# A change to a kernel

A Trainium2 kernel in Tile for eight cores. Each change is traced through the code before it is run; then its result is given, and at the end why.

## The inputs

From the reference program:

~~~python
kernel_name = 'mk_seq_preln_d1_jaxref_r4_321969'
~~~

The reference program's inputs, by name, type and shape, before any split over the cores:

~~~text
L0_attn_x: bfloat16 [1, 2048, 512]
L0_attn_Wq: bfloat16 [2048, 512]
L0_attn_Wk: bfloat16 [512, 512]
L0_attn_Wv: bfloat16 [512, 512]
L0_attn_Wo: bfloat16 [512, 2048]
L0_ffn_w_cls: bfloat16 [64, 512]
L0_ffn_bias: bfloat16 [64]
L0_ffn_w_gate_up: bfloat16 [32, 512, 512]
L0_ffn_w_down: bfloat16 [32, 256, 512]
~~~

## The kernel

This version passes the check below. Lines that stand in the diff are not repeated here, as marked.

~~~python
import numpy as np
import ml_dtypes
import concourse.bass as bass
from concourse import mybir
from concourse.kernels.custom_comms.mesh import (
    tile_mesh_allgather_device,
    tile_mesh_alltoall_device,
)
BF = mybir.dt.bfloat16
F32 = mybir.dt.float32
I32 = mybir.dt.int32
U32 = mybir.dt.uint32
AF = mybir.ActivationFunctionType
OP = mybir.AluOpType
AX = mybir.AxisListType
G8 = [list(range(8))]
KV = ("core_a", "core_b")
ALL = ("core_a", "core_b", "hbm")
S, D, HD = 2048, 512, 128
# ... lines 20 to 25 stand in the diff
        "L0_attn_Wk": (KV, None),
        "L0_attn_Wv": (KV, None),
        "L0_attn_Wo": (None, KV),
        "L0_ffn_w_gate_up": (ALL, None, None),
        "L0_ffn_w_down": (ALL, None, None),
    }
def bc(ap, axis, n):
    shape = list(ap.shape)
    shape[axis] = n
    return ap.broadcast_to(shape)
def _tables():
    inv = 1.0 / 10000.0 ** (np.arange(0, HD, 2, dtype=np.float32) / HD)
    t = np.arange(S, dtype=np.float32)
    fr = np.outer(t, inv).astype(np.float32)
    emb = np.concatenate([fr, fr], -1)
    cs = np.stack([np.cos(emb).T, np.sin(emb).T], 1)
    cs = cs.reshape(HD, 2, 2, HALF).transpose(2, 0, 1, 3)
    return np.ascontiguousarray(cs).astype(ml_dtypes.bfloat16)
def _consts():
    k = np.arange(128)
    ident = np.eye(128)
    rot = np.zeros((128, 128))
    for m in range(64):
        rot[m + 64, m] = -1.0
        rot[m, m + 64] = 1.0
# ... lines 51 to 74 stand in the diff
    hm_d = nc.inline_tensor(hm, name="half_tab")
    pid_s = SY.partition_id()
    pid_v = V.partition_id()
    with tc.tile_pool(name="sb", bufs=1) as sb, \
# ... lines 79 to 95 stand in the diff
        A.dma_start(out=wn[:, 2:6, :], in_=ins["L0_attn_Wq"][:, :].rearrange("(n p) d -> p n d", p=128))
        cs = sb.tile([128, 2, HALF], BF, name="cs")
        SY.dma_start(out=cs[:], in_=cs_d[bass.ds(pid_s % 2, 1)].rearrange("o d c t -> (o d) c t"))
        hm_t = sb.tile([128, 1], F32, name="hm_t")
        SY.dma_start(out=hm_t[:], in_=hm_d[bass.ds(pid_s, 1)].rearrange("o p f -> (o p) f"))
        won = sb.tile([128, 4, D], BF, name="won")
# ... lines 102 to 112 stand in the diff
        P.memset(zero[:], 0.0)
        acc = dr.tile([3072, D], BF, name="acc")
        accv = acc[:].rearrange("(n p) d -> p n d", p=128)
        for e in range(4):
            SY.dma_start(out=wgu[:, e], in_=ins["L0_ffn_w_gate_up"][e].rearrange("(k p) f -> p k f", p=128))
            SY.dma_start(out=wdn[:, e], in_=ins["L0_ffn_w_down"][e].rearrange("(k p) f -> p k f", p=128))
        for j in range(4):
            SY.dma_start(out=accv[:, j * 4:j * 4 + 4, :], in_=zero[:])
        ident = cst[:, 0:128]
        rot = cst[:, 128:256]
# ... lines 123 to 387 stand in the diff
                for f in range(2):
                    for k in range(4):
# ... lines 390 to 419 stand in the diff
~~~

## The check

Each version is built for the chip and then run in the instruction-level simulator with its race detector on. The run must end, and the outputs must be finite and agree with the reference within bounds. A version can fail by a data race, a semaphore race, a deadlock, NaN or inf, wrong values, a read of memory that it has not written, or a refusal by the build. The simulator fills memory that was never written with NaN and refuses most reads of bytes that still belong to an earlier tile. Tile gives a tile its slot at its first write; tiles of one tag take their slots in the order in which the code first writes them, while other ready work may be reordered; a deadlock over slots is found when the kernel is built.

## Change 1, to the kernel above

~~~diff
--- before.py
+++ after.py
@@ -20,6 +20,8 @@
 HALF = 1024
 NT = 8
 VE = 132
+XE = 544
+PE_ = 640
 def input_shard_spec():
     return {
         "L0_attn_Wq": (KV, None),
@@ -51,24 +53,27 @@
     caus = (k[None, :] >= k[:, None]).astype(np.float64)
     strict = (k[:, None] < k[None, :]).astype(np.float64)
     ones = np.ones((128, 128))
-    i32 = np.tile(np.arange(32)[None], (128, 1))
+    i32 = np.tile(np.repeat(np.arange(32), 4)[None], (128, 1))
     i8 = np.tile(np.arange(8)[None], (128, 1))
-    jj = np.tile(np.arange(16)[None], (128, 1))
-    c = np.concatenate([ident, rot, caus, strict, ones, i32, i8, jj], 1)
+    jj = np.tile(np.arange(16)[None] + 1, (128, 1))
+    pick = (k[:, None] // 4 == np.arange(32)[None]).astype(np.float64)
+    diag = np.tile((k[:, None] % 4 == np.arange(4)[None]).astype(np.float64), (1, 16))
+    c = np.concatenate([ident, rot, caus, strict, ones, i32, i8, jj, pick, diag], 1)
     return c.astype(ml_dtypes.bfloat16)
 def kernel(tc, ins, outs):
     nc = tc.nc
     V, A, P, T, SY = nc.vector, nc.scalar, nc.gpsimd, nc.tensor, nc.sync
     x = ins["L0_attn_x"][0]
     out = outs[0][0]
-    cst_d = nc.inline_tensor(_consts(), name="cst_tab")
+    cst_np = _consts()
+    cst_d = nc.inline_tensor(cst_np, name="cst_tab")
     cs_d = nc.inline_tensor(_tables(), name="rope_tab")
     f32c = np.zeros((128, 16), np.float32)
     f32c[:, 0] = np.arange(128)
     f32c[:, 1] = 1e-5
-    f32c[:, 2] = -0.5
+    f32c[:, 2] = 1e-6
     for c in range(8):
-        f32c[:, 8 + c] = 2048 + c * 128 + np.arange(128)
+        f32c[:, 8 + c] = 2048 + c * 128 + np.arange(128) + 128
     fc_d = nc.inline_tensor(f32c, name="f32_tab")
     hm = np.zeros((8, 128, 1), np.float32)
     hm[1::2] = 1.0
@@ -79,17 +84,21 @@
             tc.tile_pool(name="wk", bufs=2) as wk, \
             tc.tile_pool(name="dr", bufs=1, space=bass.MemoryType.DRAM) as dr, \
             tc.tile_pool(name="ps", bufs=1, space=bass.MemoryType.PSUM) as ps:
-        def bank(dtype=F32, tag="mm", bufs=3, shape=None):
-            n = 512 if dtype == F32 else 1024
-            return ps.tile(shape or [128, n], dtype, tag=tag, bufs=bufs, name=tag)
+        def bank(dtype=F32, shape=None):
+            if dtype == F32:
+                return ps.tile(shape or [128, 512], dtype, tag="mm", bufs=6, name="mm")
+            return ps.tile(shape or [128, 1024], dtype, tag="tr", bufs=2, name="tr")
+        def work(shape, dtype, name, bufs=3):
+            return wk.tile(shape, dtype, name=name, bufs=bufs)
+        A.preload_act_table_set("natural_log_exp_and_others")
         xt = sb.tile([128, NT, D], BF, name="xt")
         xh = x[bass.ds((pid_s % 2) * HALF, HALF), :].rearrange("(n p) d -> p n d", p=128)
-        cst = sb.tile([128, 5 * 128 + 56], BF, name="cst")
-        SY.dma_start(out=xt[:, 0:2, :], in_=xh[:, 0:2, :])
-        A.dma_start(out=cst[:], in_=cst_d[:, :])
-        SY.dma_start(out=xt[:, 2:8, :], in_=xh[:, 2:8, :])
+        cst = sb.tile([128, cst_np.shape[1]], BF, name="cst")
         fc = sb.tile([128, 16], F32, name="fc")
         A.dma_start(out=fc[:], in_=fc_d[:, :])
+        A.dma_start(out=cst[:], in_=cst_d[:, :])
+        for b in range(4):
+            SY.dma_start(out=xt[:, 2 * b:2 * b + 2, :], in_=xh[:, 2 * b:2 * b + 2, :])
         wn = sb.tile([128, 6, D], BF, name="wn")
         A.dma_start(out=wn[:, 0, :], in_=ins["L0_attn_Wk"][:, :])
         A.dma_start(out=wn[:, 1, :], in_=ins["L0_attn_Wv"][:, :])
@@ -102,11 +111,11 @@
         SY.dma_start(out=won[:], in_=ins["L0_attn_Wo"][:, :].rearrange("(n p) d -> p n d", p=128))
         wcn = sb.tile([64, D], BF, name="wcn")
         SY.dma_start(out=wcn[:], in_=ins["L0_ffn_w_cls"][:, :])
+        xo = sb.tile([128, 2, D], BF, name="xo")
+        for hh in range(2):
+            SY.dma_start(out=xo[:, hh, :], in_=x[bass.ds(pid_s * 128 + hh * HALF, 128), :])
         biasb = sb.tile([128, 64], BF, name="biasb")
         SY.dma_start(out=biasb[:], in_=bc(ins["L0_ffn_bias"][:].unsqueeze(0), 0, 128))
-        xo = sb.tile([128, 2, D], BF, name="xo")
-        for hh in range(2):
-            SY.dma_start(out=xo[:, hh, :], in_=x[bass.ds(pid_s * 128 + hh * HALF, 128), :])
         wgu = sb.tile([128, 4, 4, D], BF, name="wgu")
         wdn = sb.tile([128, 4, 2, D], BF, name="wdn")
         zero = sb.tile([128, 4, D], BF, name="zero")
@@ -123,265 +132,324 @@
         caus = cst[:, 256:384]
         strict = cst[:, 384:512]
         ones = cst[:, 512:640]
-        io32 = cst[:, 640:672]
-        io8 = cst[:, 672:680]
-        io16 = cst[:, 680:696]
-        identf = sb.tile([128, 128], F32, name="identf")
-        V.tensor_copy(identf[:], ident)
+        io32 = cst[:, 640:768]
+        io8 = cst[:, 768:776]
+        io16 = cst[:, 776:792]
+        pick = cst[:, 792:824]
+        diag = cst[:, 824:888].rearrange("p (c e) -> p c e", e=4)
         wT = sb.tile([128, 6, 4, 128], BF, name="wT")
-        for r in range(6):
-            pt = bank(BF, "tr", 2, [128, 4, 128])
+        def wtrans(r):
+            pt = bank(BF, [128, 4, 128])
             for k in range(4):
                 T.transpose(pt[:, k, :], wn[:, r, k * 128:(k + 1) * 128], ident)
             A.copy(wT[:, r], pt[:])
-        xnT = sb.tile([128, 4, HALF], BF, name="xnT")
-        def rstd_of(mv, n, tag):
-            ve = wk.tile([128, n], F32, name="ve" + tag)
-            rs = wk.tile([128, n], F32, name="rs" + tag)
-            P.tensor_scalar(ve[:], mv[:, :, 1], 1e-5, None, op0=OP.add)
-            P.tensor_tensor(rs[:], ve[:], bc(fc[:, 2:3], 1, n), op=OP.pow)
-            return rs
-        for b in range(4):
-            st = wk.tile([128, 2, 6], F32, name="st")
-            mv = wk.tile([128, 2, 2], F32, name="mv")
+        arena = sb.tile([128, 9, HALF], BF, name="arena")
+        xnT = arena[:, 0:4, :]
+        def ln1(b):
+            st = work([128, 2, 6], F32, "st", 2)
+            mv = work([128, 2, 2], F32, "mv", 2)
             for i in range(2):
                 V.bn_stats(st[:, i, :], xt[:, 2 * b + i, :])
                 V.bn_aggr(mv[:, i, :], st[:, i, :])
-            rs = rstd_of(mv, 2, "1")
+            rs = work([128, 2], F32, "rs", 2)
+            lv = work([128, 2], F32, "lv", 2)
+            A.activation(lv[:], mv[:, :, 1], AF.Ln, bias=fc[:, 1:2])
+            A.activation(rs[:], lv[:], AF.Exp, scale=-0.5)
             for i in range(2):
                 t = 2 * b + i
-                xn = wk.tile([128, D], BF, name="xn")
+                xn = work([128, D], BF, "xn")
                 V.tensor_scalar(xn[:], xt[:, t, :], mv[:, i, 0:1], rs[:, i:i + 1], op0=OP.subtract, op1=OP.mult)
-                pt = bank(BF, "tr", 2, [128, 4, 128])
+                pt = bank(BF, [128, 4, 128])
                 for k in range(4):
                     T.transpose(pt[:, k, :], xn[:, k * 128:(k + 1) * 128], ident)
-                (V.tensor_copy if t % 2 == 0 else A.copy)(xnT[:, :, t * 128:(t + 1) * 128], pt[:])
-        fT = sb.tile([128, 5, HALF], BF, name="fT")
+                A.copy(xnT[:, :, t * 128:(t + 1) * 128], pt[:])
+        fT = arena[:, 4:9, :]
         def proj(row, slot, hf):
             pq = bank()
             tok = slice(hf * 512, hf * 512 + 512)
             for k in range(4):
                 T.matmul(pq[:], lhsT=wT[:, row, k, :], rhs=xnT[:, k, tok], start=k == 0, stop=k == 3)
-            qb = wk.tile([128, 512], BF, name="qb")
+            qb = work([128, 512], BF, "qb")
             A.copy(qb[:], pq[:])
-            qc = wk.tile([128, 512], BF, name="qc")
-            qs = wk.tile([128, 512], BF, name="qs")
+            qc = work([128, 512], BF, "qc")
+            qs = work([128, 512], BF, "qs")
             V.tensor_tensor(qc[:], qb[:], cs[:, 0, tok], op=OP.mult)
             P.tensor_tensor(qs[:], qb[:], cs[:, 1, tok], op=OP.mult)
             pr = bank()
             T.matmul(pr[:], lhsT=ident, rhs=qc[:], start=True, stop=False)
             T.matmul(pr[:], lhsT=rot, rhs=qs[:], start=False, stop=True)
-            r = wk.tile([128, 512], BF, name="rr")
+            r = work([128, 512], BF, "rr")
             A.activation(r[:], pr[:], AF.Relu, scale=-1.0)
-            e = wk.tile([128, 512], BF, name="ee")
+            e = work([128, 512], BF, "ee")
             A.activation(e[:], r[:], AF.Exp, scale=-1.0)
             V.scalar_tensor_tensor(fT[:, slot, tok], pr[:], 1.0, e[:], op0=OP.add, op1=OP.max)
-        for hf in range(2):
-            proj(0, 0, hf)
         ve = sb.tile([128, NT, VE], BF, name="vext")
-        V.memset(ve[:, :, 128:VE], 1.0)
+        P.memset(ve[:, :, 128:VE], 1.0)
         kf = sb.tile([128, NT, 128], BF, name="kf")
-        for b in range(2):
+        pre = sb.tile([128, NT + 1, VE], F32, name="pre")
+        P.memset(pre[:, 0, :], 0.0)
+        def vproj(b):
             pv = bank(shape=[128, 4, 128])
             for i in range(4):
                 t = 4 * b + i
                 for k in range(4):
                     T.matmul(pv[:, i, :], lhsT=xnT[:, k, t * 128:(t + 1) * 128], rhs=wT[:, 1, k, :], start=k == 0, stop=k == 3)
             A.copy(ve[:, 4 * b:4 * b + 4, 0:128], pv[:])
-            pt = bank(BF, "tr", 2, [128, 4, 128])
+        def kstate(b):
+            pt = bank(BF, [128, 4, 128])
             for i in range(4):
                 t = 4 * b + i
                 T.transpose(pt[:, i, :], fT[:, 0, t * 128:(t + 1) * 128], ident)
             V.tensor_copy(kf[:, 4 * b:4 * b + 4, :], pt[:])
-        pre = sb.tile([128, NT + 1, VE], F32, name="pre")
-        V.memset(pre[:, 0, :], 0.0)
-        for c0 in range(0, NT, 3):
-            dl = bank(shape=[128, 3, VE])
-            for t in range(c0, min(c0 + 3, NT)):
-                T.matmul(dl[:, t - c0, :], lhsT=kf[:, t, :], rhs=ve[:, t, :], start=True, stop=True)
-                V.tensor_tensor(pre[:, t + 1, :], dl[:, t - c0, :], pre[:, t, :], op=OP.add)
+            for c0 in range(4 * b, 4 * b + 4, 2):
+                dl = bank(shape=[128, 2, VE])
+                for t in range(c0, c0 + 2):
+                    T.matmul(dl[:, t - c0, :], lhsT=kf[:, t, :], rhs=ve[:, t, :], start=True, stop=True)
+                for t in range(c0, c0 + 2):
+                    V.tensor_tensor(pre[:, t + 1, :], dl[:, t - c0, :], pre[:, t, :], op=OP.add)
+        wtrans(0)
+        ln1(0)
+        ln1(1)
+        wtrans(1)
+        proj(0, 0, 0)
+        ln1(2)
+        ln1(3)
+        vproj(0)
+        proj(0, 0, 1)
+        kstate(0)
+        vproj(1)
+        wtrans(2)
+        kstate(1)
         st_mine = sb.tile([128, VE], BF, name="st_mine")
         V.tensor_copy(st_mine[:], pre[:, NT, :])
         st_all = sb.tile([128, 8, VE], BF, name="st_all")
         tile_mesh_allgather_device(tc, st_all[:], st_mine[:], "R P F -> S P R F", replica_groups=G8)
         for h in range(4):
-            for hf in range(2):
-                proj(2 + h, 1 + h, hf)
+            if h:
+                wtrans(2 + h)
+            proj(2 + h, 1 + h, 0)
         woT = sb.tile([128, 4, D], BF, name="woT")
         for h in range(4):
-            pt = bank(BF, "tr", 2, [128, 4, 128])
+            pt = bank(BF, [128, 4, 128])
             for o in range(4):
                 T.transpose(pt[:, o, :], won[:, o, h * 128:(h + 1) * 128], ident)
             A.copy(woT[:, h, :].rearrange("p (o c) -> p o c", o=4), pt[:])
-        wcT = sb.tile([128, 4, 64], F32, name="wcT")
-        pt = bank(BF, "tr", 2, [128, 4, 64])
+        wcT = sb.tile([128, 4, 64], BF, name="wcT")
+        pt = bank(BF, [128, 4, 64])
         for k in range(4):
             T.transpose(pt[:, k, :], wcn[:, k * 128:(k + 1) * 128], ident[0:64, 0:64])
-        A.copy(wcT[:], pt[:])
+        V.tensor_copy(wcT[:], pt[:])
+        wwc = sb.tile([128, 4, 64], BF, name="wwc")
+        pw = bank(shape=[128, 5, 64])
+        for h in range(4):
+            for o in range(4):
+                T.matmul(pw[:, h, :], lhsT=won[:, o, h * 128:(h + 1) * 128], rhs=wcT[:, o, :], start=o == 0, stop=o == 3)
+        for k in range(4):
+            T.matmul(pw[:, 4, :], lhsT=ones, rhs=wcT[:, k, :], start=k == 0, stop=k == 3)
+        V.tensor_copy(wwc[:], pw[:, 0:4, :])
+        rwc = sb.tile([128, 64], F32, name="rwc")
+        V.tensor_copy(rwc[:], pw[:, 4, :])
         sinit = sb.tile([128, VE], BF, name="sinit")
         sview = st_all[:].rearrange("p (g h) f -> p g h f", h=2)
         V.tensor_scalar(sinit[:], sview[:, bass.ds(pid_v // 2, 1), 0, :].rearrange("p o f -> p (o f)"), hm_t[:], None, op0=OP.mult)
         scb = sb.tile([128, NT, VE], BF, name="scb")
-        V.tensor_tensor(scb[:], pre[:, 0:NT, :], bc(sinit[:].unsqueeze(1), 1, NT), op=OP.add)
-        part = sb.tile([128, NT, D], BF, name="part")
-        for c in range(NT):
+        for c in range(0, NT, 2):
+            V.tensor_tensor(scb[:, c:c + 2, :], pre[:, c:c + 2, :], bc(sinit[:].unsqueeze(1), 1, 2), op=OP.add)
+        partw = sb.tile([128, NT, PE_ // 2], I32, name="part")
+        partb, partf = partw[:].bitcast(BF), partw[:].bitcast(F32)
+        pms, ots = {}, {}
+        def score(c):
             tok = slice(c * 128, (c + 1) * 128)
-            sc = scb[:, c, :]
             pscore = bank(shape=[128, 4, 128])
             T.matmul(pscore[:], lhsT=fT[:, 0, tok], rhs=fT[:, 1:5, tok], start=True, stop=True)
-            pm = wk.tile([128, 4, 128], BF, name="pm")
-            V.tensor_tensor(pm[:], pscore[:], bc(caus.unsqueeze(1), 1, 4), op=OP.mult)
-            num = ps.tile([128, 4, 256], F32, tag="num", bufs=1, name="num")
+            pms[c] = work([128, 4, 128], BF, "pm")
+            V.tensor_tensor(pms[c][:], pscore[:], bc(caus.unsqueeze(1), 1, 4), op=OP.mult)
+        def attend(c):
+            tok = slice(c * 128, (c + 1) * 128)
+            den = bank(shape=[128, 4, 128])
+            num = bank(shape=[128, 4, 128])
+            T.matmul(den[:], lhsT=bc(scb[:, c, 128:129], 1, 128), rhs=fT[:, 1:5, tok], start=True, stop=False)
+            T.matmul(den[:], lhsT=ones, rhs=pms[c][:], start=False, stop=True)
+            T.matmul(num[:], lhsT=scb[:, c, 0:128], rhs=fT[:, 1:5, tok], start=True, stop=False)
+            T.matmul(num[:], lhsT=ve[:, c, 0:128], rhs=pms[c][:], start=False, stop=True)
+            lnd = work([128, 4, 128], F32, "lnd")
+            A.activation(lnd[:], den[:], AF.Ln, bias=fc[:, 2:3])
+            rec = work([128, 4, 128], F32, "rec")
+            A.activation(rec[:], lnd[:], AF.Exp, scale=-1.0)
+            ots[c] = work([128, 4, 128], BF, "oT")
+            V.tensor_tensor(ots[c][:], num[:], rec[:], op=OP.mult)
+        def outproj(c):
+            po = bank()
+            pl = ps.tile([128, 64], F32, tag="tr", bufs=2, name="pl")
             for h in range(4):
-                T.matmul(num[:, h, 0:129], lhsT=fT[:, 1 + h, tok], rhs=sc[:, 0:129], start=True, stop=False)
-                T.matmul(num[:, h, 0:129], lhsT=pm[:, h, :], rhs=ve[:, c, 0:129], start=False, stop=True)
-            den = wk.tile([128, 4], F32, name="den")
-            V.tensor_scalar(den[:], num[:, :, 128], 1e-6, None, op0=OP.add)
-            rec = wk.tile([128, 4], F32, name="rec")
-            V.reciprocal(rec[:], den[:])
-            ob = wk.tile([128, 4, 128], BF, name="ob")
-            V.tensor_tensor(ob[:], num[:, :, 0:128], bc(rec[:].unsqueeze(2), 2, 128), op=OP.mult)
-            pt = bank(BF, "tr", 2, [128, 4, 128])
-            for h in range(4):
-                T.transpose(pt[:, h, :], ob[:, h, :], ident)
-            oT = wk.tile([128, 4, 128], BF, name="oT")
-            A.copy(oT[:], pt[:])
-            po = bank()
-            for h in range(4):
-                T.matmul(po[:], lhsT=oT[:, h, :], rhs=woT[:, h, :], start=h == 0, stop=h == 3)
-            (V.tensor_copy if c % 2 == 0 else A.copy)(part[:, c, :], po[:])
-        got = sb.tile([128, 8, D], BF, name="got")
-        tile_mesh_alltoall_device(tc, got[:], part[:], replica_groups=G8)
-        gv = got[:].rearrange("p (g h) f -> p g h f", h=2)
+                T.matmul(po[:], lhsT=ots[c][:, h, :], rhs=woT[:, h, :], start=h == 0, stop=h == 3)
+                T.matmul(pl[:], lhsT=ots[c][:, h, :], rhs=wwc[:, h, :], start=h == 0, stop=h == 3)
+            A.copy(partb[:, c, 0:512], po[:])
+            V.tensor_copy(partf[:, c, 256:320], pl[:])
+        score(0)
+        for c in range(NT):
+            if c < 4:
+                proj(2 + c, 1 + c, 1)
+            if c + 1 < NT:
+                score(c + 1)
+            attend(c)
+            if c:
+                outproj(c - 1)
+            if c == 5:
+                xoT = sb.tile([128, 2, 4, 128], BF, name="xoT")
+                px_ = bank(shape=[128, 2, 64])
+                for hh in range(2):
+                    pt = bank(BF, [128, 4, 128])
+                    for k in range(4):
+                        T.transpose(pt[:, k, :], xo[:, hh, k * 128:(k + 1) * 128], ident)
+                    A.copy(xoT[:, hh], pt[:])
+                    for k in range(4):
+                        T.matmul(px_[:, hh, :], lhsT=xoT[:, hh, k, :], rhs=wcT[:, k, :], start=k == 0, stop=k == 3)
+                xlog = sb.tile([128, 2, 64], F32, name="xlog")
+                V.tensor_copy(xlog[:], px_[:])
+        outproj(NT - 1)
+        it8 = sb.tile([128, 8, 64], BF, name="it8")
+        P.tensor_copy(it8[:], bc(io8.unsqueeze(2), 2, 64))
+        hit = sb.tile([128, 8, 16, 4], BF, name="hit")
+        for e in range(4):
+            P.tensor_copy(hit[:, :, :, e], bc(io16.unsqueeze(1), 1, 8))
+        got = sb.tile([128, 8, PE_ // 2], I32, name="got")
+        tile_mesh_alltoall_device(tc, got[:], partw[:], replica_groups=G8)
+        gv = got[:].bitcast(BF).rearrange("p (g h) f -> p g h f", h=2)
+        gl = got[:].bitcast(F32).rearrange("p (g h) f -> p h f g", h=2)
+        lraw = sb.tile([128, 2, 64], F32, name="lraw")
+        lsum = sb.tile([128, 2, 64], F32, name="lsum")
+        V.tensor_reduce(lsum[:], gl[:, :, 256:320, :], axis=AX.X, op=OP.add)
+        V.tensor_tensor(lraw[:], lsum[:], xlog[:], op=OP.add)
         x1 = sb.tile([128, 2, D], F32, name="x1")
-        xn2 = sb.tile([128, 2, D], BF, name="xn2")
-        st = wk.tile([128, 2, 6], F32, name="st")
-        mv = wk.tile([128, 2, 2], F32, name="mv")
+        st = wk.tile([128, 2, 6], F32, name="st2")
+        mv = wk.tile([128, 2, 2], F32, name="mv2")
+        rs = wk.tile([128, 2], F32, name="rs2")
+        nmr = wk.tile([128, 2], F32, name="nmr")
+        lc = sb.tile([128, 2, 64], F32, name="lc")
         for hh in range(2):
             px = bank()
             T.matmul(px[:], lhsT=ident, rhs=xo[:, hh, :], start=True, stop=False)
             for g in range(4):
-                T.matmul(px[:], lhsT=ident, rhs=gv[:, g, hh, :], start=False, stop=g == 3)
+                T.matmul(px[:], lhsT=ident, rhs=gv[:, g, hh, 0:512], start=False, stop=g == 3)
             V.bn_stats(st[:, hh, :], px[:])
             A.copy(x1[:, hh, :], px[:])
             V.bn_aggr(mv[:, hh, :], st[:, hh, :])
-        rs = rstd_of(mv, 2, "2")
-        xn2f = sb.tile([128, 2, D], F32, name="xn2f")
-        xn2T = sb.tile([128, 2, 4, 128], F32, name="xn2T")
-        plog = bank(shape=[128, 2, 64])
-        for hh in range(2):
-            V.tensor_scalar(xn2f[:, hh, :], x1[:, hh, :], mv[:, hh, 0:1], rs[:, hh:hh + 1], op0=OP.subtract, op1=OP.mult)
-            P.tensor_copy(xn2[:, hh, :], xn2f[:, hh, :])
-            pt = bank(shape=[128, 4, 128])
-            for k in range(4):
-                T.transpose(pt[:, k, :], xn2f[:, hh, k * 128:(k + 1) * 128], identf[:])
-            (V.tensor_copy if hh == 0 else A.copy)(xn2T[:, hh], pt[:])
-            for k in range(4):
-                T.matmul(plog[:, hh, :], lhsT=xn2T[:, hh, k, :], rhs=wcT[:, k, :], start=k == 0, stop=k == 3)
+            nm = wk.tile([128, 1], F32, name="nm")
+            V.tensor_scalar(nm[:], mv[:, hh, 0:1], -1.0, None, op0=OP.mult)
+            V.scalar_tensor_tensor(lc[:, hh, :], rwc[:], nm[:], lraw[:, hh, :], op0=OP.mult, op1=OP.add)
+        lnv = wk.tile([128, 2], F32, name="lnv")
+        A.activation(lnv[:], mv[:, :, 1], AF.Ln, bias=fc[:, 1:2])
+        A.activation(rs[:], lnv[:], AF.Exp, scale=-0.5)
         nmx = wk.tile([128, 2], F32, name="nmx")
-        V.tensor_reduce(nmx[:], plog[:], axis=AX.X, op=OP.max, negate=True)
-        sc_ = sb.tile([128, 2, 64], F32, name="sc_")
+        V.tensor_reduce(nmx[:], lc[:], axis=AX.X, op=OP.max, negate=True)
+        V.tensor_tensor(nmr[:], nmx[:], rs[:], op=OP.mult)
+        ex = sb.tile([128, 2, 64], F32, name="ex")
         ssum = wk.tile([128, 2], F32, name="ssum")
         for hh in range(2):
-            A.activation(sc_[:, hh, :], plog[:, hh, :], AF.Exp, bias=nmx[:, hh:hh + 1], accum_out=ssum[:, hh:hh + 1])
-        srec = wk.tile([128, 2], F32, name="srec")
-        V.reciprocal(srec[:], ssum[:])
-        V.tensor_tensor(sc_[:], sc_[:], bc(srec[:].unsqueeze(2), 2, 64), op=OP.mult)
+            A.activation(ex[:, hh, :], lc[:, hh, :], AF.Exp, scale=rs[:, hh:hh + 1], bias=nmr[:, hh:hh + 1], accum_out=ssum[:, hh:hh + 1])
         sel = sb.tile([128, 2, 64], F32, name="sel")
-        V.tensor_tensor(sel[:], sc_[:], bc(biasb[:].unsqueeze(1), 1, 2), op=OP.add)
         m8 = wk.tile([128, 2, 8], F32, name="m8")
         rep = sb.tile([128, 2, 64], F32, name="rep")
         for hh in range(2):
+            V.scalar_tensor_tensor(sel[:, hh, :], biasb[:], ssum[:, hh:hh + 1], ex[:, hh, :], op0=OP.mult, op1=OP.add)
             V.max(m8[:, hh, :], sel[:, hh, :])
             V.match_replace(rep[:, hh, :], m8[:, hh, :], sel[:, hh, :], -1e30)
+        msend = sb.tile([128, 8, 2, 4], BF, name="msend")
+        V.tensor_tensor(msend[:].rearrange("p s h e -> p h s e"), rep[:, :, 0:32].rearrange("p h (s e) -> p h s e", e=4),
+                        sel[:, :, 0:32].rearrange("p h (s e) -> p h s e", e=4), op=OP.not_equal)
+        mrecv = sb.tile([128, 8, 8], BF, name="mrecv")
+        tile_mesh_alltoall_device(tc, mrecv[:], msend[:].rearrange("p s h e -> p s (h e)"), replica_groups=G8)
         msk = sb.tile([128, 2, 64], F32, name="msk")
         V.tensor_tensor(msk[:], rep[:], sel[:], op=OP.not_equal)
         wsel = sb.tile([128, 2, 64], F32, name="wsel")
-        V.tensor_tensor(wsel[:], sc_[:], msk[:], op=OP.mult)
+        V.tensor_tensor(wsel[:], ex[:], msk[:], op=OP.mult)
         ws = wk.tile([128, 2, 2], F32, name="ws")
         V.tensor_reduce(ws[:], wsel[:].rearrange("p a (b c) -> p a b c", b=2), axis=AX.X, op=OP.add)
         wt_ = wk.tile([128, 2], F32, name="wt_")
         V.tensor_tensor(wt_[:], ws[:, :, 0], ws[:, :, 1], op=OP.add)
-        V.tensor_scalar(wt_[:], wt_[:], 1e-20, None, op0=OP.add)
+        V.scalar_tensor_tensor(wt_[:], ssum[:], 1e-20, wt_[:], op0=OP.mult, op1=OP.add)
         wr = wk.tile([128, 2], F32, name="wr")
         V.reciprocal(wr[:], wt_[:])
-        V.tensor_scalar(wr[:], wr[:], 1.5, None, op0=OP.mult)
         wz = wk.tile([128, 2], F32, name="wz")
         V.tensor_tensor(wz[:], ws[:, :, 1], wr[:], op=OP.mult)
+        V.tensor_scalar(wz[:], wz[:], 1.5 * 1.5, 1.5, op0=OP.mult, op1=OP.add)
         gsc = wk.tile([128, 2], F32, name="gsc")
-        V.scalar_tensor_tensor(gsc[:], wz[:], 1.0, wr[:], op0=OP.add, op1=OP.mult)
-        gt = sb.tile([128, 2, 32], F32, name="gt")
-        V.tensor_tensor(gt[:], wsel[:, :, 0:32], bc(gsc[:].unsqueeze(2), 2, 32), op=OP.mult)
-        gsend = sb.tile([128, 8, 2, 4], BF, name="gsend")
-        for hh in range(2):
-            V.scalar_tensor_tensor(
-                gsend[:, :, hh, :], gt[:, hh, :].rearrange("p (s e) -> p s e", e=4), 1e-30,
-                msk[:, hh, 0:32].rearrange("p (s e) -> p s e", e=4), op0=OP.max, op1=OP.mult)
-        grecv = sb.tile([128, 8, 8], BF, name="grecv")
-        tile_mesh_alltoall_device(tc, grecv[:], gsend[:].rearrange("p s h e -> p s (h e)"), replica_groups=G8)
-        xall = dr.tile([2, 8, 128, D], BF, name="xall")
+        V.tensor_tensor(gsc[:], wz[:], wr[:], op=OP.mult)
+        xn2 = sb.tile([128, 2, XE], BF, name="xn2")
+        V.tensor_tensor(xn2[:, :, 512:544], wsel[:, :, 0:32], bc(gsc[:].unsqueeze(2), 2, 32), op=OP.mult)
+        for hh in range(2):
+            V.tensor_scalar(xn2[:, hh, 0:512], x1[:, hh, :], mv[:, hh, 0:1], rs[:, hh:hh + 1], op0=OP.subtract, op1=OP.mult)
+        warm = wk.tile([128, 2], F32, name="warm")
+        A.activation(warm[:], ssum[:], AF.Silu)
+        xall = dr.tile([2, 8, 128, XE], BF, name="xall")
         tile_mesh_allgather_device(
             tc, xall[:].rearrange("n r p d -> p r n d"), xn2[:], "R p n d -> S p R n d", replica_groups=G8)
-        grj = grecv[:].rearrange("p r (h e) -> p h r e", h=2)
-        gj = sb.tile([128, 16, 4], BF, name="gj")
-        V.tensor_copy(gj[:].rearrange("p (h r) e -> p h r e", h=2), grj)
-        mj = sb.tile([128, 16, 4], BF, name="mj")
-        V.tensor_scalar(mj[:], gj[:], 0.0, None, op0=OP.is_gt)
+        grj = mrecv[:].rearrange("p r (h e) -> p h r e", h=2)
+        off = sb.tile([128, 16, 4], F32, name="off")
+        V.tensor_scalar(off[:].rearrange("p (h r) e -> p h r e", h=2), grj, -4096.0, 4096.0, op0=OP.mult, op1=OP.add)
         ppos = bank(shape=[128, 16, 4])
-        T.matmul(ppos[:], lhsT=strict, rhs=mj[:], start=True, stop=False)
+        T.matmul(ppos[:], lhsT=strict, rhs=grj, start=True, stop=False)
         for j in range(15):
-            T.matmul(ppos[:, j + 1:16, :], lhsT=ones, rhs=bc(mj[:, j, :].unsqueeze(1), 1, 15 - j), start=False, stop=j == 14)
-        off = sb.tile([128, 64], F32, name="off")
-        mjf = mj[:].rearrange("p j e -> p (j e)")
-        V.tensor_scalar(off[:], mjf, -4096.0, 4096.0, op0=OP.mult, op1=OP.add)
+            src = mrecv[:, j % 8, (j // 8) * 4:(j // 8) * 4 + 4]
+            T.matmul(ppos[:, j + 1:16, :], lhsT=ones, rhs=bc(src.unsqueeze(1), 1, 15 - j), start=False, stop=j == 14)
         posi = sb.tile([128, 64], I32, name="posi")
-        V.tensor_tensor(posi[:], ppos[:].rearrange("p j e -> p (j e)"), off[:], op=OP.add)
+        V.tensor_tensor(posi[:], ppos[:].rearrange("p j e -> p (j e)"), off[:].rearrange("p j e -> p (j e)"), op=OP.add)
         ai = sb.tile([128, 64], I32, name="ai")
         bi = sb.tile([128, 64], I32, name="bi")
-        V.tensor_scalar(ai[:], posi[:], 3, None, op0=OP.arith_shift_right)
-        V.tensor_scalar(bi[:], posi[:], 7, None, op0=OP.bitwise_and)
+        V.tensor_scalar(bi[:], posi[:], 5, None, op0=OP.arith_shift_right)
+        V.tensor_scalar(ai[:], posi[:], 31, None, op0=OP.bitwise_and)
         ab = sb.tile([128, 64], BF, name="ab")
         bb = sb.tile([128, 64], BF, name="bb")
+        V.tensor_copy(bb[:], bi[:])
         V.tensor_copy(ab[:], ai[:])
-        V.tensor_copy(bb[:], bi[:])
-        A1 = sb.tile([128, 64, 32], BF, name="A1")
-        B1 = sb.tile([128, 64, 4, 8], BF, name="B1")
-        V.tensor_tensor(B1[:, :, 3, :], bc(bb[:].unsqueeze(2), 2, 8), bc(io8.unsqueeze(1), 1, 64), op=OP.is_equal)
-        V.tensor_scalar(B1[:, :, 1, :], B1[:, :, 3, :], fc[:, 0:1], None, op0=OP.mult)
-        V.tensor_tensor(B1[:, :, 2, :], B1[:, :, 3, :], bc(gj[:].rearrange("p j e -> p (j e)").unsqueeze(2), 2, 8), op=OP.mult)
-        hi64 = sb.tile([128, 16, 4], BF, name="hi64")
-        V.tensor_copy(hi64[:], bc(io16.unsqueeze(2), 2, 4))
-        V.tensor_tensor(B1[:, :, 0, :], B1[:, :, 3, :], bc(hi64[:].rearrange("p j e -> p (j e)").unsqueeze(2), 2, 8), op=OP.mult)
-        V.tensor_tensor(A1[:], bc(ab[:].unsqueeze(2), 2, 32), bc(io32.unsqueeze(1), 1, 64), op=OP.is_equal)
-        psl = bank(shape=[128, 4, 4, 8])
+        oh = sb.tile([128, 8, 64], BF, name="oh")
+        B1 = sb.tile([128, 2, 8, 64], BF, name="B1")
+        A1 = sb.tile([128, 16, 32, 4], BF, name="A1")
+        V.tensor_tensor(oh[:], bc(bb[:].unsqueeze(1), 1, 8), it8[:], op=OP.is_equal)
+        V.tensor_tensor(B1[:, 0], oh[:], hit[:].rearrange("p b j e -> p b (j e)"), op=OP.mult)
+        V.tensor_scalar(B1[:, 1], oh[:], fc[:, 0:1], None, op0=OP.mult)
+        abj = ab[:].rearrange("p (j e) -> p j e", e=4)
+        for j0 in range(0, 16, 4):
+            V.tensor_tensor(A1[:, j0:j0 + 4], bc(abj[:, j0:j0 + 4, :].unsqueeze(2), 2, 32),
+                            bc(io32.rearrange("p (a e) -> p a e", e=4).unsqueeze(1), 1, 4), op=OP.is_equal)
+        psl = bank(shape=[128, 16, 4])
         for j in range(16):
-            T.matmul(psl[:], lhsT=A1[:, 4 * j:4 * j + 4, :], rhs=B1[:, 4 * j:4 * j + 4], start=j == 0, stop=j == 15)
-        sl = sb.tile([128, 4, 2, 4], F32, name="sl")
+            T.matmul(psl[:], lhsT=A1[:, j].rearrange("p a e -> p (a e)"), rhs=B1[:, :, :, 4 * j:4 * j + 4].rearrange("p v b e -> p (v b) e"),
+                     start=j == 0, stop=j == 15)
+        slm = sb.tile([128, 2, 2, 4, 4], BF, name="slm")
+        V.tensor_tensor(slm[:].rearrange("p v h q e -> p (v h q) e"), psl[:], diag, op=OP.mult)
+        pslot = bank(shape=[128, 2, 2, 4])
+        for q in range(4):
+            T.matmul(pslot[32 * q:32 * q + 32], lhsT=pick, rhs=slm[:, :, :, q, :], start=True, stop=True)
+        sl = sb.tile([128, 2, 8], F32, name="sl")
+        V.tensor_copy(sl[:], pslot[:].rearrange("p v h e -> p v (h e)"))
+        tokf = sb.tile([128, 8], F32, name="tokf")
+        V.scalar_tensor_tensor(tokf[:], sl[:, 0, :], 128.0, sl[:, 1, :], op0=OP.mult, op1=OP.add)
+        gidx = sb.tile([128, 8], U32, name="gidx")
+        V.tensor_scalar(gidx[:], tokf[:], -128.0, 0.0, op0=OP.add, op1=OP.max)
+        unu = sb.tile([128, 8], F32, name="unu")
+        V.scalar_tensor_tensor(unu[:], tokf[:], 64.0, fc[:, 8:16], op0=OP.is_lt, op1=OP.mult)
+        sidx = sb.tile([128, 8], U32, name="sidx")
+        V.scalar_tensor_tensor(sidx[:], tokf[:], -128.0, unu[:], op0=OP.add, op1=OP.add)
+        xflat = xall[:].rearrange("n r p d -> (n r p) d")
+        xgs = {}
         for e in range(4):
-            for bq in range(4):
-                src = psl[32 * e:32 * e + 32, e].rearrange("p v (h b) -> p h v b", h=2)[:, :, :, bq]
-                (V.tensor_copy if bq % 2 == 0 else A.copy)(sl[32 * bq:32 * bq + 32, e], src)
-        tokf = sb.tile([128, 8], F32, name="tokf")
-        slv = sl[:].rearrange("p e h v -> p (e h) v")
-        V.scalar_tensor_tensor(tokf[:], slv[:, :, 0], 128.0, slv[:, :, 1], op0=OP.mult, op1=OP.add)
-        gidx = sb.tile([128, 8], U32, name="gidx")
-        V.tensor_copy(gidx[:], tokf[:])
-        unu = sb.tile([128, 8], F32, name="unu")
-        V.tensor_scalar(unu[:], slv[:, :, 3], -1.0, 1.0, op0=OP.mult, op1=OP.add)
-        V.tensor_tensor(unu[:], unu[:], fc[:, 8:16], op=OP.mult)
-        sidx = sb.tile([128, 8], U32, name="sidx")
-        V.tensor_tensor(sidx[:], tokf[:], unu[:], op=OP.add)
-        xflat = xall[:].rearrange("n r p d -> (n r p) d")
+            for hh in range(2):
+                xg = wk.tile([128, XE], BF, name="xg", bufs=8)
+                i = 4 * hh + e
+                P.indirect_dma_start(out=xg[:], out_offset=None, in_=xflat, in_offset=bass.IndirectOffsetOnAxis(ap=gidx[:, i:i + 1], axis=0))
+                xgs[e, hh] = xg
         for e in range(4):
-            xgT = wk.tile([128, 4, 256], BF, name="xgT")
+            xgT = work([128, 4, 256], BF, "xgT")
+            sg_ = work([128, 2], F32, "sgate")
             for hh in range(2):
-                xg = wk.tile([128, D], BF, name="xg", bufs=4)
-                i = 2 * e + hh
-                P.indirect_dma_start(out=xg[:], out_offset=None, in_=xflat, in_offset=bass.IndirectOffsetOnAxis(ap=gidx[:, i:i + 1], axis=0))
-                pt = bank(BF, "tr", 2, [128, 4, 128])
+                xg = xgs[e, hh]
+                pt = bank(BF, [128, 4, 128])
                 for k in range(4):
                     T.transpose(pt[:, k, :], xg[:, k * 128:(k + 1) * 128], ident)
                 V.tensor_copy(xgT[:, :, hh * 128:hh * 128 + 128], pt[:])
+                V.tensor_copy(sg_[:, hh:hh + 1], xg[:, bass.ds(pid_v * 4 + (512 + e), 1)])
             pgu = []
             for gu in range(2):
                 pg = bank(shape=[128, 2, 256])
@@ -390,30 +458,30 @@
                         c0 = gu * 256 + f * 128
                         T.matmul(pg[:, f, :], lhsT=wgu[:, e, k, c0:c0 + 128], rhs=xgT[:, k, :], start=k == 0, stop=k == 3)
                 pgu.append(pg)
-            sg = wk.tile([128, 2, 256], BF, name="sg")
+            sg = work([128, 2, 256], BF, "sg")
             A.activation(sg[:], pgu[0][:], AF.Silu)
-            act = wk.tile([128, 2, 256], BF, name="act")
+            act = work([128, 2, 256], BF, "act")
             V.tensor_tensor(act[:], pgu[1][:], sg[:], op=OP.mult)
             for hh in range(2):
-                i = 2 * e + hh
+                i = 4 * hh + e
                 py = bank()
                 for f in range(2):
                     T.matmul(py[:], lhsT=act[:, f, hh * 128:hh * 128 + 128], rhs=wdn[:, e, f, :], start=f == 0, stop=f == 1)
-                yb = wk.tile([128, D], BF, name="yb")
-                A.activation(yb[:], py[:], AF.Copy, scale=sl[:, e, hh, 2:3])
+                yb = work([128, D], BF, "yb", 4)
+                A.activation(yb[:], py[:], AF.Copy, scale=sg_[:, hh:hh + 1])
                 P.indirect_dma_start(
                     out=acc[:], out_offset=bass.IndirectOffsetOnAxis(ap=sidx[:, i:i + 1], axis=0),
                     in_=yb[:], in_offset=None, compute_op=OP.add)
-        yr = sb.tile([128, 8, 2, D], BF, name="yr")
+        yr = arena[:, 0:8, :].rearrange("p s (n d) -> p s n d", n=2)
         tile_mesh_alltoall_device(
-            tc, yr[:], acc[0:2048].rearrange("(n s p) d -> p s n d", n=2, s=8), "R p S n d -> S p R n d", replica_groups=G8)
+            tc, yr, acc[0:2048].rearrange("(n s p) d -> p s n d", n=2, s=8), "R p S n d -> S p R n d", replica_groups=G8)
         fin = sb.tile([128, 2, D], BF, name="fin")
         for hh in range(2):
             pf = bank()
             for r in range(8):
                 T.matmul(pf[:], lhsT=ident, rhs=yr[:, r, hh, :], start=r == 0, stop=r == 7)
             V.tensor_tensor(fin[:, hh, :], pf[:], x1[:, hh, :], op=OP.add)
-        fall = sb.tile([128, 8, 2, D], BF, name="fall")
-        tile_mesh_allgather_device(tc, fall[:], fin[:], "R p n d -> S p R n d", replica_groups=G8)
+        fall = wgu[:].rearrange("p a (b c) d -> p (a b) c d", b=2)
+        tile_mesh_allgather_device(tc, fall, fin[:], "R p n d -> S p R n d", replica_groups=G8)
         for hh, q in ((0, SY), (1, A)):
             q.dma_start(out=out[hh * HALF:(hh + 1) * HALF, :].rearrange("(r p) d -> p r d", p=128), in_=fall[:, :, hh, :])
~~~

### Trace

1. The hunks in order.
   - Constants: `XE`, `PE_`; `_consts` gains `pick` and `diag`, `i32` is repeated by 4, `jj` starts at 1. `fc` column 2 becomes 1e-6 and columns 8..15 gain 128.
   - Pools: `mm` has 6 bufs, `tr` 2; `work` defaults to 3 bufs. `cst` takes its width from the table, and the loads are reordered.
   - `identf` goes; `arena` holds `xnT` and `fT`; rstd becomes Ln/Exp.
   - `proj`, `vproj`, `kstate` are interleaved; `wwc`, `rwc` are new.
   - Attention is transposed (`den`, `num` in [dv, h·t]). Router logits travel in `part`, width 320 words.
   - Router: `lc`, `ex`, `msend`/`mrecv`; gates ride in `xn2` columns 512:544.
   - Slots: `A1`, `B1`, `psl`, `slm`, `pslot`, `gidx`, `sidx`; gathers run first.
   - Tail: `yr` is a view of `arena`, `fall` of `wgu`; `i = 4 * hh + e`.

2. Constant slices. Width is 640+128+8+16+32+64 = 888. `io32` 640:768, `io8` to 776, `io16` to 792, `pick` to 824, `diag` to 888. These agree. All values are at most 127 and exact in bf16.

3. PSUM: 6+2 = 8 banks. `pl` uses `tag="tr"` at 256 bytes, inside a bank. `pw` is 5·64·4 = 1280 bytes, `dl` 1056, `psl` 256.
   `pw` runs five groups one after another. A later `start=True` clears written bits over the bank but no data, as the Trainium skill's PSUM page states, and no earlier group is resumed.

4. Can slots wait in a circle? Per attention trip `mm` is first written by pq, pr, pscore, den, num, po. Each is drained by ACT or VectorE without needing a later `mm` tile. `pms` has at most two alive at once (score(c+1) precedes attend(c)), and `ots` two (outproj(c-1) follows attend(c)); both have 3 slots. All eight `xg` are alive together in `bufs=8`. In the MoE, two `pg`, then `py`, fit six. At c=5, `px_` is first written after its first transposes and does not block `tr`. No circle appears.

5. Are the projections ready? `proj(0,0,0)` needs tiles 0..3, written by ln1(0), ln1(1). Trip c=0 runs `proj(2,1,1)`; c=3 runs `proj(5,4,1)` and then score(4), the first use of tokens 512 on in `fT` slots 1 to 4. Row 2 is transposed before the loop that skips h=0, rows 3..5 inside it. `pre` entries 1..8 are written by kstate(0), kstate(1) before `st_mine`.

6. Attention algebra. `num` sums `scb[:, c, 0:128]` (dk, dv) against q, plus `ve` (key, dv) against `pms` (key, h·q), giving [dv, h·q]. `den` uses a step-0 stationary `bc(scb[:, c, 128:129], 1, 128)` plus `ones`, hence the same sum on each partition. The ELU-type features are positive, and 1e-6 keeps Ln finite. `oT` is directly the stationary operand for `woT`. Each VectorE op here has one PSUM input.

7. Packed exchange. `partb` columns 0:512 are words 0:256; `partf` 256:320 are the last 64. Every word of each c is written before the exchange. `gl[:, :, 256:320, :]` is [128,2,64,4] and reduces over g. `wwc[in, 64]` contracts `won` over output dims, so `pl` is the attention's part of the logits; `xlog` adds x's part. `lc` subtracts mean times `rwc`, the class column sums. Rounding `wwc` to bf16 is an error of the same kind as rounding `part`; a rare top-8 flip remains possible.

8. Router scaling. `ex` is unnormalized; `sel = bias*ssum + ex` is the old `sel` times `ssum`, so the order holds. Old gate: (1.5·z/w + 1)·1.5/w. New: (2.25·z/w + 1.5)/w. These are equal, and `1e-20*ssum` scales likewise.

9. Slot indices. For pos = 37: bi = 1, ai = 5. For pos = 255: bi = 7, ai = 31. An unselected token has pos at least 4096, bi at least 128, and no hit in 0..7. `psl` row a·4+e, column (v,b), e'; `diag` keeps e = e'. `pick` sums the four rows of a into partition 32q+a, with b = 4h+q. So hh = pos//128 and partition = pos%128, as wanted. The four `pslot` matmuls write distinct quadrants, each with its own start, which the PSUM page calls independent.

10. Token 0 at j=0: v0 = 1, tokf = 128, `gidx` = 0, `unu` = 0, `sidx` = 0. Last: j=15, p=127 gives 2175, row 2047. Empty slot: tokf = 0, `gidx` = 0 by the max, `sidx` = −128 + 2176 + 128c + p = 2048 + 128c + p, at most 3071 of 3072. Its nonzero gate reaches only those spare rows, which the exchange `acc[0:2048]` leaves out. Column i = 4hh+e matches `sl`'s (h e).

11. Gate read: `bass.ds(pid_v * 4 + (512 + e), 1)` peaks at 28+515 = 543 of 544. The gate column is pid·4+e, matching `(s e)` in `msend`.

12. Operand shapes: `T.matmul(ppos[:], lhsT=strict, rhs=grj, ...)` writes [128,16,4] from [128,2,8,4]. Both hold 64 columns, and (h r) order equals j order, so streaming is right. Whether the builder demands equal dims is not printed; the Trainium skill does not say. This stays open as a build risk.

13. Reuse of `arena`: can a peer's `yr` write meet this core's fT reads? A peer's `acc` needs its gathers, which need this core's `xn2`, which needs `got`. A core's rstd and `xn2` depend on its own attention through the exchange. Similarly a peer's `fin` needs this core's `acc`, after every `wgu` matmul. The helper's ready handshake is left out. The data chain orders both, and both views merge with regular strides.

14. Space. `sb` in bytes, padded to 32:
   - Through `zero`: 56288.
   - `wT` 6144, `arena` 18432, `vext` 2112, `kf` 2048, `pre` 4768, states 288+2112: 92192.
   - `woT` to `scb` 7776: 99968.
   - `part`, `xoT`, `xlog`, `it8`, `hit`, `got`: 125056.
   - `lraw` to `xn2` 10624: 135680.
   - Slot tiles 8768: 144448; `fin` 2048: 146496.

   `wk`: LN tiles 320, `xn` 3072, proj 15360, `pm` 3072, `lnd`+`rec` 12288, `oT` 3072, small 1088, `xg` 8704, `xgT` 6144, `sgate` 96, `sg`+`act` 6144, `yb` 4096: 63456. The total is 209952 against about 208 KiB. It fits by about 2,900 bytes if the collective helpers take little SBUF; their code is not printed.

15. Other new accesses: Pool touches only SBUF (`it8`, `hit`, memsets). `warm` is written and never read, which is harmless. `fc` is loaded first, before Ln's bias reads it.

16. Weighing: no certain fault was found. The remaining risks are the build (matmul dims in step 12, about 2,900 bytes spare in step 14) and routing precision (step 7). The riskiest new access is the remote write into `arena`, closed by the chain `partw` → `got` → `xn2` → `xall` → `acc` → `yr`. The forecast is a pass.

Verdict before the run: it passes the check (chance of passing: 73 in 100).

### Result

The version passed the check.

## Why change 1 passed

A near version produced NaN or inf:

~~~text
concourse.bass_interp.WorkerFailure: Worker process crashed during simulation: 1 (exit code 1), 7 (exit code 1)
Worker 1 raised bass_rust.NonfiniteError: part_556 has 39 nan elements, 0.047607421875%
(The other workers' errors are in this exception's `raised`, and on stderr.)
~~~

From that version to this one:

~~~diff
--- before.py
+++ after.py
@@ -256,5 +256,6 @@
         for c in range(0, NT, 2):
             V.tensor_tensor(scb[:, c:c + 2, :], pre[:, c:c + 2, :], bc(sinit[:].unsqueeze(1), 1, 2), op=OP.add)
-        part = sb.tile([128, NT, PE_], BF, name="part")
+        partw = sb.tile([128, NT, PE_ // 2], I32, name="part")
+        partb, partf = partw[:].bitcast(BF), partw[:].bitcast(F32)
         pms, ots = {}, {}
         def score(c):
@@ -284,6 +285,6 @@
                 T.matmul(po[:], lhsT=ots[c][:, h, :], rhs=woT[:, h, :], start=h == 0, stop=h == 3)
                 T.matmul(pl[:], lhsT=ots[c][:, h, :], rhs=wwc[:, h, :], start=h == 0, stop=h == 3)
-            A.copy(part[:, c, 0:512], po[:])
-            V.tensor_copy(part[:, c, 512:640].bitcast(F32), pl[:])
+            A.copy(partb[:, c, 0:512], po[:])
+            V.tensor_copy(partf[:, c, 256:320], pl[:])
         score(0)
         for c in range(NT):
@@ -313,10 +314,11 @@
         for e in range(4):
             P.tensor_copy(hit[:, :, :, e], bc(io16.unsqueeze(1), 1, 8))
-        got = sb.tile([128, 8, PE_], BF, name="got")
-        tile_mesh_alltoall_device(tc, got[:], part[:], replica_groups=G8)
-        gv = got[:].rearrange("p (g h) f -> p g h f", h=2)
+        got = sb.tile([128, 8, PE_ // 2], I32, name="got")
+        tile_mesh_alltoall_device(tc, got[:], partw[:], replica_groups=G8)
+        gv = got[:].bitcast(BF).rearrange("p (g h) f -> p g h f", h=2)
+        gl = got[:].bitcast(F32).rearrange("p (g h) f -> p h f g", h=2)
         lraw = sb.tile([128, 2, 64], F32, name="lraw")
         lsum = sb.tile([128, 2, 64], F32, name="lsum")
-        V.tensor_reduce(lsum[:], gv[:, :, :, 512:640].bitcast(F32).rearrange("p g h e -> p h e g"), axis=AX.X, op=OP.add)
+        V.tensor_reduce(lsum[:], gl[:, :, 256:320, :], axis=AX.X, op=OP.add)
         V.tensor_tensor(lraw[:], lsum[:], xlog[:], op=OP.add)
         x1 = sb.tile([128, 2, D], F32, name="x1")
~~~

The near version breaks at the packed exchange, where `part` carries bf16 rows and fp32 logits in one tile. In the near version the tile is `BF`, and `part[:, c, 512:640].bitcast(F32)` stores each logit as two bf16 elements. The low half of a fp32 is arbitrary mantissa bits, and read as bf16 some have an all-ones exponent.

The message fits: 39 elements at 0.047607421875% gives 81920 = 128·640, one chunk of `part`. It holds 128·64 = 8192 low halves, and about one in 256 random halves would be NaN, roughly 32. The message names no instruction; the reader is likely the all-to-all moving a chunk as bf16.

The passing version declares `partw` and `got` as `I32`. The transfer carries integers, and each float view covers only words written in that type: `partb[:, c, 0:512]` (words 0:256) is read through `gv[:, g, hh, 0:512]`, and `partf[:, c, 256:320]` through `gl[:, :, 256:320, :]`.

The message states no rule, but its element count and the diff together show one: values are tested for finiteness in the dtype of the access. Only the element type of the move changes, so the near version's bytes may be sound on a chip (not run).

The trace in hindsight. The forecast was right. Step 7 came closest: it matched `partb` 0:512 to words 0:256 and `partf` 256:320 to the rest. It never asked why the carrier is `I32`, so the risk the near version shows was left unexamined, and step 16 named `arena` as riskiest instead. The sum in step 14 recounts to 146496 + 63456 = 209952, leaving about 2,900 bytes. The result settles the operand shapes of step 12, that space, and the rounding in step 7 for these inputs. Steps 13 and 14 leaned on the collective helpers, whose code is not printed.

To carry over. When fp32 values are packed beside bf16 in one tile that is moved whole, check the dtype of the move: in this simulator a bf16 carrier can show fp32 low halves as NaN, while an integer carrier with matching float views at each end passed.
